# A change to a kernel

A Trainium2 kernel in raw Bass. Each change is traced through the code before it is run; then its result is given, and at the end why.

## The inputs

From the reference program:

~~~python
kernel_name = 'mk_decoder_postln_d2_seqx_r4_d4b7d4'
~~~

The reference program's inputs, by name, type and shape:

~~~text
x: float32 [2, 1024, 256]
ctx_1024: float32 [2, 154, 256]
L0_attn_Wqkv: float32 [768, 256]
L0_attn_Wout: float32 [256, 256]
L0_ffn_W_r: float32 [256, 256]
L0_ffn_W_k: float32 [256, 256]
L0_ffn_W_v: float32 [256, 256]
L0_ffn_mu_r: float32 [256]
L0_ffn_mu_k: float32 [256]
L1_attn_gate_W: float32 [2304, 256]
L1_attn_value_W: float32 [256, 256]
L1_attn_gamma: float32 [256]
L1_attn_beta: float32 [256]
L1_ffn_input_patterns: float32 [2048, 256]
L1_ffn_process_input_weights: float32 [1024, 2048]
L1_ffn_process_values: float32 [1024, 128]
L1_ffn_output_input_weights: float32 [2048, 128]
L1_ffn_output_patterns: float32 [2048, 256]
~~~

## The kernel

This version passes the check below. Parts that the changes do not touch are left out, as marked.

~~~python
from contextlib import ExitStack
import concourse.bass as bass
# ... lines 3 to 8 stand in the diff
P = 128
SHIFTS = (0, -32, -16, -4, -1, 1, 4, 16, 32)
HALO = 32
BIG = 1e30
EPS = 1e-5
def decoder(nc, x, ctx_in, w_qkv, w_out, w_r, w_k, w_v, mu_r, mu_k, gate_w, value_w, gamma, beta,
            in_pat, proc_w, proc_v, out_w, out_pat, out, wave_d, wave_r, upto=99):
    B, L, D = x.shape
    TOK = B * L
    NT = TOK // P
    NG = 4
    G = TOK // NG
    TB = L // P
# ... lines 22 to 31 left out
    NIN, NPROC, NOUT, DPV = in_pat.shape[0], proc_w.shape[0], out_w.shape[0], proc_v.shape[1]
    KIN, KPROC, KOUT = max(NIN // 8, 64), max(NPROC // 8, 32), max(NOUT // 8, 64)
    with ExitStack() as top:
        block_stack = ExitStack()
        def sb(stack, name, shape, dt=F32):
            return stack.enter_context(nc.sbuf_tensor(name, shape, dt))
        def sem(name):
            return top.enter_context(nc.semaphore(name))
        X = sb(top, "X", [P, NT, D])
        XT = [sb(top, f"XT{i}", [P, 2, TOK]) for i in range(2)]
        ident = sb(top, "ident", [P, P])
        ones = sb(top, "ones", [P, P])
        nhalf = sb(top, "nhalf", [P, 4])
        bigt = sb(top, "bigt", [P, C * B * T * W // P // 8])
        res = sb(top, "res", [P, 2, 4, D])
# ... lines 47 to 50 left out
        ctxA = [sb(top, f"ctxA{b}", [P, D]) for b in range(B)]
        ctxB = [sb(top, f"ctxB{b}", [P, D]) for b in range(B)]
        ctxBB = sb(top, "ctxBB", [P, D])
# ... lines 54 to 59 left out
        wsT = sb(a_mem, "wsT", [P, 5, 2, D])
# ... lines 61 to 78 left out
        oT = sb(at_mem, "oT", [P, 2, TOK])
# ... lines 80 to 118 left out
        w_mem.close()
        p_mem = ExitStack()
        tmpa = sb(p_mem, "tmpa", [P, L])
# ... lines 122 to 156 stand in the diff
        M = [PS[:, 2 + i, :] for i in range(6)]
        ld_wq, ld_ws, ld_wg, ld_ctx, ld_vec = (sem(n) for n in ("ld_wq", "ld_ws", "ld_wg", "ld_ctx", "ld_vec"))
        ld_x = [sem(f"ld_x{g}") for g in range(NG)]
        consts = sem("consts")
        tp_done, tp_out = sem("tp_done"), sem("tp_out")
        dv = sem("dv")
        q_mm, q_sb, k_mm, k_sb, v_mm, v_sb = (sem(n) for n in ("q_mm", "q_sb", "k_mm", "k_sb", "v_mm", "v_sb"))
        s_mm, s_sub, w_exp, nd_mm, o_sb = (sem(n) for n in ("s_mm", "s_sub", "w_exp", "nd_mm", "o_sb"))
        par_ok = sem("par_ok")
        NL = range(1, 7)
        pm = [None] + [sem(f"pm{n}") for n in NL]
        rs = [None] + [sem(f"rs{n}") for n in NL]
        vr = [None] + [sem(f"vr{n}") for n in NL]
        sd = [None] + [sem(f"sd{n}") for n in NL]
        xo = [None] + [sem(f"xo{n}") for n in NL]
# ... lines 172 to 174 left out
        vv_mm, vv_sb, halo, g_mm, g_sig, g_mul, acc_sb, at_mm, at_rd = (
            sem(n) for n in ("vv_mm", "vv_sb", "halo", "g_mm", "g_sig", "g_mul", "acc_sb", "at_mm", "at_rd"))
        wt_half, k_free, c_zero, big_ok = sem("wt_half"), sem("k_free"), sem("c_zero"), sem("big_ok")
        a_ok, sq_sb, c2_sb, d_mm, d_max, d_rt, dw_fill, big_st, dw_st, dw_ld = (
            sem(n) for n in ("a_ok", "sq_sb", "c2_sb", "d_mm", "d_max", "d_rt", "dw_fill", "big_st", "dw_st", "dw_ld"))
        w_init, w_min, w_row, w_edge = (sem(n) for n in ("w_init", "w_min", "w_row", "w_edge"))
        rw_st = [sem(f"rw_st{i}") for i in range(-(-T // 16))]
        rrA_ld, rrB_ld, pad_ok, z_ok, io_f, z_mm, p_ok = (
            sem(n) for n in ("rrA_ld", "rrB_ld", "pad_ok", "z_ok", "io_f", "z_mm", "p_ok"))
        chased = [sem(f"chased{b}") for b in range(B)]
# ... lines 185 to 194 stand in the diff
        TP_E = TP_X1 + NT
        TP_X2 = TP_E + NT
# ... lines 197 to 206 stand in the diff
            n = min(T, t0 + STEP) - t0
            STORES[t0] = 2 * B if (t0 + 1) % RING + n > RING else B
        def stored(eng, t):
            eng.wait_ge(rw_st[t // STEP], 16 * STORES[t // STEP * STEP])
        block = block_stack.enter_context(nc.Block())
        def rows(w):
            return w.rearrange("(r p) c -> p r c", p=P)
        @block.sync
        def _(sp):
# ... lines 216 to 248 left out
            for b in range(B):
# ... lines 250 to 252 left out
                sp.dma_start(skewed(wave_d, b, P, SB_), chunks(Drow[32 * b:32 * b + SB_, 2, :])).then_inc(dw_st, 16)
            sp.wait_ge(dw_st, 64)
            sp.wait_ge(dw_fill, 1)
# ... lines 256 to 261 stand in the diff
                sp.wait_ge(w_row, t1)
                for b in range(B):
                    s0 = (t0 + 1) % RING
# ... lines 265 to 270 left out
                if t0 < tA <= t1:
# ... lines 272 to 274 left out
                    for b in range(B):
                        sp.dma_start(chunks(Rc[:, b, 1:L + 1]), skewed(wave_r, b, 0, P)).then_inc(rrA_ld, 16)
                        sp.dma_start(chunks(Rp[1:P, b, 1:L + 1]), skewed(wave_r, b, 0, P - 1)).then_inc(rrA_ld, 16)
            for s0 in range(0, T, STEP):
                sp.wait_ge(rw_st[s0 // STEP], 16 * STORES[s0])
            for b in range(B):
                q0 = 32 * b
                sp.dma_start(chunks(Rc[q0:q0 + SB_, 2, 1:L + 1]), skewed(wave_r, b, P, SB_)).then_inc(rrB_ld, 16)
                sp.dma_start(chunks(Rp[q0:q0 + SB_, 2, 1:L + 1]), skewed(wave_r, b, P - 1, SB_)).then_inc(rrB_ld, 16)
            if upto <= 5:
                sp.wait_ge(xo[5], NT)
# ... lines 286 to 294 stand in the diff
                if n >= 3:
                    sp.wait_ge(pw_used, n - 2)
                sp.dma_start(pwt[:, n % 3, :], rows(proc_w)[:, n % NP_, :]).then_inc(ld_pw[n % 3], 16)
            for g in range(NG):
                sp.wait_ge(xo[6], 4 * g + 4)
                sp.dma_start(ot[:, 4 * g:4 * g + 4, :], X[:, 4 * g:4 * g + 4, :]).then_inc(out_st, 16)
            sp.wait_ge(out_st, 16 * NG)
# ... lines 302 to 313 left out
        def _(pool):
# ... lines 315 to 352 left out
            nc.gpsimd.iota(Zi[0:1, 0:2, :], pattern=[[1, 2 * L]], base=0, channel_multiplier=0).then_inc(io_f, 1)
            nc.gpsimd.memset(zrow[:, :, S:S + 1], float(2 * (L - 1))).then_inc(io_f, 1)
# ... lines 355 to 359 left out
            for g in range(NG):
                inv_std(vr[5], sd[5], g)
# ... lines 362 to 373 stand in the diff
        @block.scalar
        def _(act):
            def pair(i):
                return TP[i % 2][:, 0:2 * P].rearrange("p (k c) -> p k c", k=2)
            def tp_copy(i, dst, n=P):
                act.wait_ge(tp_done, i + 1)
                nc.scalar.copy(dst, pair(i)[:, :, 0:n]).then_inc(tp_out, 1)
            def x_copy(first, buf, t):
                tp_copy(first + t, XT[buf][:, :, P * t:P * t + P])
# ... lines 383 to 403 left out
            for t in range(NT + 2):
                if t < NT:
# ... lines 406 to 408 left out
                    nc.scalar.activation(Et[:, t % 4, :], M[4 + t % 2][:, 0:S], ACT.Exp, scale=float(D) ** -0.5,
                                         bias=nmx[:, t:t + 1], accum_out=ssum[:, t:t + 1]).then_inc(l_exp, 1)
# ... lines 411 to 434 left out
            for u in range(8):
                c, g = u // NG, u % NG
                act.wait_ge(vv_mm, u + 1)
                c0 = HALO + (g % 2) * G
# ... lines 439 to 446 left out
            for t in range(NT):
                x_copy(TP_X4, 0, t)
                if t % 4 == 3:
                    g = t // 4
                    act.wait_ge(tp_out, TP_X4 + t + 1)
                    for k in range(2):
                        nc.scalar.activation(XT[1][:, k, G * g:G * g + G], XT[0][:, k, G * g:G * g + G], ACT.Square).then_inc(sq_sb, 1)
            for u in range(2 * NG):
                g, r = u // 2, u % 2
                b, h = g // 2, g % 2
                act.wait_ge(d_max, u + 1)
# ... lines 458 to 498 stand in the diff
                if i >= 2:
                    pe.wait_ge(tp_out, i - 1)
                nc.tensor.transpose(TP[i % 2][0:lo.shape[1], 0:n], lo, ident[0:n, 0:n])
                nc.tensor.transpose(TP[i % 2][0:hi.shape[1], P:P + n], hi, ident[0:n, 0:n]).then_inc(tp_done, 1)
            def turn_tile(i, src, n=P):
                turn(i, src[:, 0:P], src[:, P:2 * P], n)
            def accumulate(dst, parts, sem_=None):
                for i, (a, b_) in enumerate(parts):
                    last = nc.tensor.matmul(dst, a, b_, start=i == 0, stop=i == len(parts) - 1)
                if sem_ is not None:
                    last.then_inc(sem_, 1)
# ... lines 510 to 549 left out
            for q in range(9):
# ... lines 551 to 558 left out
                if q >= 1:
# ... lines 560 to 562 left out
                    for j in range(4):
# ... lines 564 to 568 left out
                        last = nc.tensor.matmul(M[5][r, :], halves[:, :, :].rearrange("p h d -> p (h d)"),
                                                Wx[:, u % 8, :], start=True, stop=True)
                    last.then_inc(nd_mm, 1)
                    side_jobs(q - 1)
            for t in range(NT):
                pe.wait_ge(o_sb, 2 * (t // 4) + 2)
# ... lines 575 to 581 stand in the diff
                for t in range(NT):
                    pe.wait_ge(xo[n], t + 1)
                    turn_tile(first + t, X[:, t, :])
            turn_x(TP_X1, 1)
            for t in range(NT + 3):
                if t < NT:
                    pe.wait_ge(tp_out, TP_X1 + t + 1)
# ... lines 589 to 640 left out
            def turn_mixed(g):
                pe.wait_ge(acc_sb, 2 * g + 2)
                pe.wait_ge(at_rd, 4 * g) if g else None
                for j in range(4):
                    for c in range(2):
                        c0 = 256 * (j % 2) + P * c
                        last = nc.tensor.transpose(M[4 + j // 2][:, c0:c0 + P], acc[:, g % 2, c, P * j:P * j + P], ident[:, :])
# ... lines 648 to 663 left out
            pe.wait_ge(tp_out, TP_X4 + NT)
            for u in range(2 * NG):
# ... lines 666 to 668 left out
                if u >= 4:
                    pe.wait_ge(d_max, u - 3)
                q0, n = (0, P) if r == 0 else (32 * b, SB_)
                cols = slice(0, P) if r == 0 else slice(P, S)
# ... lines 673 to 678 stand in the diff
                for n, (i0, cnt_) in enumerate(((0, P), (P, SB_))):
                    q0 = 0 if n == 0 else 32 * b
                    for e in range(2):
                        last = nc.tensor.matmul(M[b][q0:q0 + cnt_, 2 * n + e:2 * n + e + 1], zrow[:, b, i0 + e:i0 + e + cnt_],
                                                ones[0:1, 0:1], start=True, stop=True)
                last.then_inc(z_mm, 1)
            for t in range(NT):
                b, c0 = t // TB, P * (t % TB)
                pe.wait_ge(p_ok, 2 * b + 2)
# ... lines 688 to 744 stand in the diff
            def tick(ins):
                ins.then_inc(dv, 1)
                steps[0] += 1
            def settle(but=0):
                dve.wait_ge(dv, steps[0] - but)
# ... lines 750 to 758 left out
            def norm(n, g, summed):
                if g >= 2:
                    dve.wait_ge(xo[n], 4 * g - 4)
                elif g == 0 and n >= 2:
                    dve.wait_ge(xo[n - 1], NT)
                for j in range(4):
                    summed(4 * g + j, res[:, g % 2, j, :]).then_inc(rs[n], 1)
                dve.wait_ge(rs[n], 4 * g + 4)
                moments(lambda j: res[:, g % 2, j, :], vr[n], g)
            def apply(n, g):
                dve.wait_ge(sd[n], g + 1)
                for j in range(4):
                    t = 4 * g + j
                    V.tensor_scalar(X[:, t, :], res[:, g % 2, j, :], mv[:, t, 0:1], rstd[:, t:t + 1],
                                    ALU.subtract, ALU.mult).then_inc(xo[n], 1)
            def plus_x(n):
                def summed(t, dst):
                    dve.wait_ge(pm[n], t + 1)
                    return V.tensor_tensor(dst, M[t % 4][:, 0:D], X[:, t, :], ALU.add)
                return summed
# ... lines 779 to 821 left out
            for g in range(NG):
                norm(1, g, plus_x(1))
                if g:
                    apply(1, g - 1)
            apply(1, NG - 1)
            if upto < 2:
                return
            for t in range(NT):
                dve.wait_ge(l_mm, t + 1)
                tick(V.tensor_reduce(mx[:, t:t + 1], M[4 + t % 2][:, 0:S], AX.X, ALU.max))
# ... lines 832 to 838 stand in the diff
                        tick(V.reciprocal(rsum[:, s:s + 1], ssum[:, s:s + 1]))
                        settle()
                        return V.scalar_tensor_tensor(out=dst, in0=M[s % 4][:, 0:D], scalar=rsum[:, s:s + 1], in1=X[:, s, :], op0=ALU.mult, op1=ALU.add)
                    norm(2, g, summed)
                    if g:
                        apply(2, g - 1)
# ... lines 845 to 853 left out
            for n in range(2):
                for b in range(B):
                    dve.wait_ge(tp_out, TP_X2 + TB * b + TB)
                    c0 = L * b
# ... lines 858 to 862 left out
                    for k in range(2):
                        dst = (mixT if n == 0 else XT[0])[:, k, c0:c0 + L]
# ... lines 865 to 908 left out
            for g in range(NG):
                b, h = g // 2, g % 2
                for c in range(2):
                    for n in range(NSH):
# ... lines 913 to 915 left out
                        dst = acc[:, g % 2, c, :] if n == 0 else pr[:, u % 4, :]
# ... lines 917 to 923 left out
                    V.tensor_tensor(acc[:, g % 2, c, :], acc[:, g % 2, c, :], pr[:, u % 4, :], ALU.add).then_inc(acc_sb, 1)
                    if c == 0 and g >= 1:
                        mixed_norm(g - 1)
            mixed_norm(NG - 1)
            if upto < 5:
                return
# ... lines 930 to 936 stand in the diff
                settle()
            tick(V.scalar_tensor_tensor(out=adump[:, :], in0=ctxBB[:, :], scalar=1.0, in1=ctxBB[:, :], op0=ALU.mult, op1=ALU.mult,
                                        accum_out=aa[:, 2:3]))
            settle()
            V.memset(Mw[:, :, :], 0.0).then_inc(c2_sb, 2)
            for u in range(2 * NG):
# ... lines 943 to 972 left out
            for n, k in enumerate((2, 0, 1)):
# ... lines 974 to 979 left out
                settle()
                tick(V.tensor_tensor(tmpa[:, :], tmpa[:, :], tmpb[:, :], ALU.mult))
                settle()
                if n:
                    dve.wait_ge(z_ok, n)
# ... lines 985 to 990 stand in the diff
                tick(V.tensor_copy(zcol[32 * b:32 * b + SB_, 2 + b, :], M[b][32 * b:32 * b + SB_, 2:4]))
                settle()
                for k in (b, 2 + b):
                    if b or k > 1:
                        dve.wait_ge(p_ok, 2 * b + (1 if k > 1 else 0))
                    tick(V.tensor_scalar(tmpa[:, :], iota2[:, :], zcol[:, k, 0:1], None, ALU.is_ge))
                    settle()
# ... lines 998 to 1083 stand in the diff
        "L1_ffn_process_input_weights", "L1_ffn_process_values", "L1_ffn_output_input_weights", "L1_ffn_output_patterns"]
def build(nc, arrays_of, upto=99):
    args = [nc.dram_tensor(f"in_{n}", a.shape, F32, kind="ExternalInput").ap() for n, a in arrays_of.items()]
    out = nc.dram_tensor("out_0", arrays_of["x"].shape, F32, kind="ExternalOutput").ap()
# ... lines 1088 to 1100 left out
~~~

## The check

Each version is built for the chip and then run in the instruction-level simulator with its race detector on. The run must end, and the outputs must be finite and agree with the reference within bounds. A version can fail by a data race, a semaphore race, a deadlock, NaN or inf, wrong values, a read of memory that it has not written, or a refusal by the build. The simulator fills memory that was never written with NaN and refuses most reads of bytes that still belong to an earlier tile. The race detector takes semaphore waits and drains, with what follows from them, as order. Queue order serves between TensorE's matmuls and transposes, except in the row-tile case below; on another engine it does not order a compute instruction's write after an earlier compute instruction's read, whatever the distance. It also counts as data races, when nothing orders them, two engines on one PSUM bank and 32-partition quadrant, reads included; two matmuls from different row tiles of one tiling mode into one bank and quadrant; and two Pool instructions in which different Q7 cores both read or both write the same 16 partitions, the cores being counted from each operand's start partition. A wait on an engine's compute instruction covers its earlier compute instructions. Most reads of SBUF or PSUM bytes last written under another tensor's name are refused, padding included.

## Change 1, to the kernel above

~~~diff
--- before.py
+++ after.py
@@ -3,6 +3,7 @@
 from concourse import mybir
 F32 = mybir.dt.float32
 I32 = mybir.dt.int32
+BF16 = mybir.dt.bfloat16
 ALU = mybir.AluOpType
 ACT = mybir.ActivationFunctionType
 AX = mybir.AxisListType
@@ -122,35 +123,38 @@
         tmpb = sb(p_mem, "tmpb", [P, L])
         Zf = sb(p_mem, "Zf", [P, L])
         Pm = sb(p_mem, "Pm", [P, 4, L])
+        owT = sb(p_mem, "owT", [P, NOUT])
+        pv = sb(p_mem, "pv", [P, NPROC // P, DPV])
+        op = sb(p_mem, "op", [P, NOUT // P, D])
+        pwt = sb(p_mem, "pwt", [P, 3, NIN])
         p_mem.close()
         b_mem.close()
+        ipraw = XT[1][:, :, :].rearrange("p k t -> p (k t)").rearrange("p (r c) -> p r c", c=D)
+        ipT = XT[0]
+        owraw = res[:, :, :, :].rearrange("p a j c -> p (a j c)").rearrange("p (r c) -> p r c", c=DPV)
         c_mem = ExitStack()
-        ipraw = sb(c_mem, "ipraw", [P, NIN // P, D])
-        ipT = sb(c_mem, "ipT", [P, 2, NIN])
-        owraw = sb(c_mem, "owraw", [P, NOUT // P, DPV])
-        owT = sb(c_mem, "owT", [P, NOUT])
-        pv = sb(c_mem, "pv", [P, NPROC // P, DPV])
-        op = sb(c_mem, "op", [P, NOUT // P, D])
-        acts = sb(c_mem, "acts", [P, B, 16])
-        lt = sb(c_mem, "lt", [P, P])
-        gt = sb(c_mem, "gt", [P, P])
-        row = sb(c_mem, "row", [P, NIN])
-        dg = sb(c_mem, "dg", [P, 2, 4, P])
-        ddump = sb(c_mem, "ddump", [P, 2, 2, P])
-        mact = sb(c_mem, "mact", [P, 16])
+        acts = sb(c_mem, "acts", [P, B, 16, 2])
+        mact = sb(c_mem, "mact", [P, B, 16])
+        before = sb(c_mem, "before", [P, P])
+        after = sb(c_mem, "after", [P, P])
+        ones_h = sb(c_mem, "ones_h", [P, P], BF16)
+        row = sb(c_mem, "row", [P, B, NIN])
+        row2 = sb(c_mem, "row2", [P, NPROC])
+        krow = sb(c_mem, "krow", [P, NIN])
+        CR = 4
+        less = sb(c_mem, "less", [P, CR, NIN], BF16)
+        tied = sb(c_mem, "tied", [P, CR, P], BF16)
+        cdump = sb(c_mem, "cdump", [P, 2, NIN], BF16)
+        cnt = sb(c_mem, "cnt", [P, 3, NPROC // P])
+        msk = sb(c_mem, "msk", [P, NPROC // P])
         wt = sb(c_mem, "wt", [P, 8])
-        cdump = sb(c_mem, "cdump", [P, 2, NIN])
-        cnt = sb(c_mem, "cnt", [P, 4, 16])
-        rank = sb(c_mem, "rank", [P, 2, 16])
-        msk = sb(c_mem, "msk", [P, 16])
+        pacc = sb(c_mem, "pacc", [P, 8])
+        pact = sb(c_mem, "pact", [P, 8])
+        pex = sb(c_mem, "pex", [P, 8])
+        sc = sb(c_mem, "sc", [P, 4])
+        agg = sb(c_mem, "agg", [P, 1])
+        oact = sb(c_mem, "oact", [P, B, 16])
         kept = sb(c_mem, "kept", [P, 16])
-        pwt = sb(c_mem, "pwt", [P, 3, NIN])
-        pacc = sb(c_mem, "pacc", [P, 8])
-        pact = sb(c_mem, "pact", [P, 16])
-        pex = sb(c_mem, "pex", [P, 8])
-        sc = sb(c_mem, "sc", [P, 8])
-        agg = sb(c_mem, "agg", [P, 1])
-        oact = sb(c_mem, "oact", [P, 16])
         c_mem.close()
         PS = top.enter_context(nc.psum_tensor("PS", [P, 8, 512], F32))
         TP = [PS[:, i, :] for i in range(2)]
@@ -185,10 +189,11 @@
         ld_ip, ld_ow, ld_pv, ld_op = sem("ld_ip"), sem("ld_ow"), sem("ld_pv"), sem("ld_op")
         ld_pw = [sem(f"ld_pw{i}") for i in range(3)]
         pw_used = sem("pw_used")
-        a_mm, a_gelu, dg_ok, bc_mm, bc_out, p_pre, p_act, c_ok = (
-            sem(n) for n in ("a_mm", "a_gelu", "dg_ok", "bc_mm", "bc_out", "p_pre", "p_act", "c_ok"))
-        e_arg, e_ok, wt_ok, tot_mm, agg_ok, oa_mm, oa_act, ko_ok, f_mm = (
-            sem(n) for n in ("e_arg", "e_ok", "wt_ok", "tot_mm", "agg_ok", "oa_mm", "oa_act", "ko_ok", "f_mm"))
+        ow_t, ow_sb, a_mm, a_gelu, m_ok, bc_mm, bc_out, row2_free, kept_ok = (
+            sem(n) for n in ("ow_t", "ow_sb", "a_mm", "a_gelu", "m_ok", "bc_mm", "bc_out", "row2_free", "kept_ok"))
+        cmp_ok, rank_mm, p_pre, p_act, c_ok, e_arg, e_ok, wt_ok, tot_mm, agg_ok, oa_mm, oa_act, kc_mm, ko_ok, f_mm = (
+            sem(n) for n in ("cmp_ok", "rank_mm", "p_pre", "p_act", "c_ok", "e_arg", "e_ok", "wt_ok", "tot_mm", "agg_ok",
+                             "oa_mm", "oa_act", "kc_mm", "ko_ok", "f_mm"))
         out_st = sem("out_st")
         TP_WQ, TP_X0, TP_CTX, TP_WS, TP_WG = 0, 6, 22, 26, 36
         TP_X1 = TP_WG + 2 * NSH
@@ -197,10 +202,30 @@
         TP_X3 = TP_X2 + NT
         TP_X4 = TP_X3 + NT
         TP_IP = TP_X4 + NT
-        TP_OW = TP_IP + NIN // P
-        TP_X5 = TP_OW + NOUT // P // 2
+        TP_X5 = TP_IP + NIN // P
         SIDE = [range(0, 4), range(4, 9), range(9, 14), range(14, 19), range(19, 24), range(24, 28), range(28, 32), range(0)]
         NP_ = NPROC // P
+        NQ = NIN // P
+        assert NOUT == NIN
+        def items(g):
+            return [("new", 4 * g + j) for j in range(4)] + [("old", h) for h in range(g)]
+        ITEMS = [(g, it) for g in range(4) for it in items(g)]
+        OPS = [4 if kind == "old" else 2 if q % 4 == 3 else 3 for _, (kind, q) in ITEMS]
+        ROWS = ([("in", 0, g) for g in range(4)] + [("in", 1, g) for g in range(3)] + [("proc", 0, g) for g in range(2)]
+                + [("in", 1, 3)] + [("out", 0, g) for g in range(4)] + [("proc", 1, g) for g in range(2)]
+                + [("out", 1, g) for g in range(4)])
+        BEHIND = {u: [] for u in range(B * NQ)}
+        BEHIND[0] += [("turn", t) for t in range(TB, TB + 4)]
+        BEHIND[2] += [("turn", t) for t in range(TB + 4, NT)]
+        for n, (b, g) in enumerate((b, g) for b in range(B) for g in range(4)):
+            if 4 * n + 5 < B * NQ:
+                BEHIND[4 * n + 5].append(("row", ("in", b, g)))
+                todo = [("rank", b, i) for i, (g_, _) in enumerate(ITEMS) if g_ == g]
+                for k in range(4):
+                    part = todo[2 * k:2 * k + 2]
+                    BEHIND.setdefault(4 * n + 6 + k, [])
+                    BEHIND[4 * n + 6 + k] += part
+        PROC_AT = 29
         STEP = 16
         STORES = {}
         for t0 in range(0, T, STEP):
@@ -256,6 +281,10 @@
             for b in range(B):
                 sp.dma_start(Dw[32 * b + 1:32 * b + 1 + C, :, :].rearrange("p t w -> p (t w)"),
                              wave_d[b * C:(b + 1) * C].rearrange("p t w -> p (t w)")).then_inc(dw_ld, 16)
+            sp.wait_ge(d_mm, 2 * NG)
+            sp.dma_start(ipraw, rows(in_pat)).then_inc(ld_ip, 16)
+            sp.wait_ge(xo[4], NT)
+            sp.dma_start(owraw, rows(out_w)).then_inc(ld_ow, 16)
             tA = P + SKEW * (C - 1)
             for t0 in list(range(0, T, STEP)):
                 t1 = min(T, t0 + STEP)
@@ -286,9 +315,6 @@
                 sp.dma_start(ot, X[:, :, :]).then_inc(out_st, 16)
                 sp.wait_ge(out_st, 16)
                 return
-            sp.wait_ge(pm[5], NT)
-            sp.dma_start(ipraw[:, :, :], rows(in_pat)).then_inc(ld_ip, 16)
-            sp.dma_start(owraw[:, :, :], rows(out_w)).then_inc(ld_ow, 16)
             sp.dma_start(pv[:, :, :], rows(proc_v)).then_inc(ld_pv, 16)
             sp.dma_start(op[:, :, :], rows(out_pat)).then_inc(ld_op, 16)
             for n in range(B * NP_):
@@ -362,12 +388,13 @@
             if upto < 6:
                 return
             pool.wait_ge(pm[5], NT)
-            nc.gpsimd.memset(lt[:, :], 1.0).then_inc(c_ok, 1)
-            nc.gpsimd.memset(gt[:, :], 1.0).then_inc(c_ok, 1)
-            pool.wait_ge(c_ok, 2)
-            nc.gpsimd.affine_select(out=lt[:, :], in_=lt[:, :], compare_op=ALU.is_gt, fill=0.0, base=0,
+            nc.gpsimd.memset(before[:, :], 1.0).then_inc(c_ok, 1)
+            nc.gpsimd.memset(after[:, :], 1.0).then_inc(c_ok, 1)
+            nc.gpsimd.memset(ones_h[:, :], 1.0).then_inc(c_ok, 1)
+            pool.wait_ge(c_ok, 3)
+            nc.gpsimd.affine_select(out=before[:, :], in_=before[:, :], compare_op=ALU.is_gt, fill=0.0, base=0,
                                     pattern=[[-1, P]], channel_multiplier=1).then_inc(c_ok, 1)
-            nc.gpsimd.affine_select(out=gt[:, :], in_=gt[:, :], compare_op=ALU.is_gt, fill=0.0, base=0,
+            nc.gpsimd.affine_select(out=after[:, :], in_=after[:, :], compare_op=ALU.is_gt, fill=0.0, base=0,
                                     pattern=[[1, P]], channel_multiplier=-1).then_inc(c_ok, 1)
             for g in range(NG):
                 inv_std(vr[6], sd[6], g)
@@ -458,41 +485,61 @@
                 q0, n = (0, P) if r == 0 else (32 * b, SB_)
                 dst = Drow[q0:q0 + n, b if r == 0 else 2, G * h:G * h + G]
                 nc.scalar.activation(dst, dst, ACT.Sqrt).then_inc(d_rt, 1)
+            for r in range(NIN // P):
+                tp_copy(TP_IP + r, ipT[:, :, P * r:P * r + P])
             act.wait_ge(io_f, 5)
             walk_back(act, nc.scalar.copy, 0)
             if upto < 6:
                 return
-            for r in range(NIN // P):
-                tp_copy(TP_IP + r, ipT[:, :, P * r:P * r + P])
-            for r in range(NOUT // P // 2):
-                tp_copy(TP_OW + r, owT[:, 2 * P * r:2 * P * r + 2 * P].rearrange("p (k c) -> p k c", k=2))
-            for t in range(NT):
+            for t in range(TB):
                 x_copy(TP_X5, 1, t)
-            for u in range(B * 16):
-                act.wait_ge(a_mm, u + 1)
-                both = PS[:, 2 + 2 * (u % 2):4 + 2 * (u % 2), :]
-                nc.scalar.activation(both, both, ACT.Gelu,
-                                     accum_out=acts[:, u // 16, u % 16:u % 16 + 1]).then_inc(a_gelu, 1)
-            def spread_copy(base, n):
-                for i in range(n):
-                    act.wait_ge(bc_mm, base + i + 1)
-                    nc.scalar.copy(row[:, 512 * i:512 * i + 512], M[(base + i) % 2]).then_inc(bc_out, 1)
-            for b in range(B):
-                o = 14 * b
-                act.wait_ge(k_free, 4 * b) if b else None
-                spread_copy(o, 4)
-                act.wait_ge(k_free, 4 * b + 1)
-                spread_copy(o + 4, 4)
+            def row_copy(what):
+                s = ROWS.index(what)
+                kind, b, g = what
+                act.wait_ge(bc_mm, s + 1)
+                if kind == "out":
+                    act.wait_ge(kept_ok, b + 1)
+                if kind == "proc" and b:
+                    act.wait_ge(row2_free, b)
+                dst = row2[:, 512 * g:512 * g + 512] if kind == "proc" else row[:, b, 512 * g:512 * g + 512]
+                nc.scalar.copy(dst, TP[0]).then_inc(bc_out, 1)
+            def proc_gelu(b):
                 act.wait_ge(p_pre, b + 1)
-                nc.scalar.activation(pact[:, 0:NP_], pacc[:, :], ACT.Gelu).then_inc(p_act, 1)
-                act.wait_ge(k_free, 4 * b + 2)
-                spread_copy(o + 8, 2)
+                nc.scalar.activation(pact[:, :], pacc[:, :], ACT.Gelu).then_inc(p_act, 1)
+            def behind(job):
+                if job[0] == "turn":
+                    x_copy(TP_X5, 1, job[1])
+                elif job[0] == "row":
+                    row_copy(job[1])
+            def proc_exp(b):
                 act.wait_ge(e_arg, b + 1)
-                nc.scalar.activation(pex[:, :], pact[:, 0:NP_], ACT.Exp, bias=sc[:, 1:2]).then_inc(e_ok, 1)
+                nc.scalar.activation(pex[:, :], pact[:, :], ACT.Exp, bias=sc[:, 1:2]).then_inc(e_ok, 1)
+            def out_gelu(b):
                 act.wait_ge(oa_mm, b + 1)
-                nc.scalar.activation(oact[:, :], M[2][:, 0:16], ACT.Gelu).then_inc(oa_act, 1)
-                act.wait_ge(k_free, 4 * b + 3)
-                spread_copy(o + 10, 4)
+                nc.scalar.activation(oact[:, b, :], TP[1][:, 16:16 + NQ], ACT.Gelu).then_inc(oa_act, 1)
+            for u in range(B * NQ):
+                b, q = u // NQ, u % NQ
+                for h in range(2):
+                    act.wait_ge(a_mm, 2 * u + h + 1)
+                    nc.scalar.activation(M[h], M[h], ACT.Gelu, accum_out=acts[:, b, q, h:h + 1]).then_inc(a_gelu, 1)
+                for job in BEHIND[u]:
+                    behind(job)
+                if u == PROC_AT:
+                    proc_gelu(0)
+                    for g in range(2):
+                        row_copy(("proc", 0, g))
+            row_copy(("in", 1, 3))
+            proc_exp(0)
+            out_gelu(0)
+            for g in range(4):
+                row_copy(("out", 0, g))
+            proc_gelu(1)
+            for g in range(2):
+                row_copy(("proc", 1, g))
+            proc_exp(1)
+            out_gelu(1)
+            for g in range(4):
+                row_copy(("out", 1, g))
         @block.tensor
         def _(pe):
             def turn(i, lo, hi, n=P):
@@ -575,7 +622,7 @@
                 pe.wait_ge(s_sub, 32)
                 if t >= 4:
                     pe.wait_ge(rs[1], t - 3)
-                accumulate(M[t % 4][:, 0:D], [(XT[0][:, k, P * t:P * t + P] if False else oT[:, k, P * t:P * t + P], wsT[:, 0, k, :]) for k in range(2)], pm[1])
+                accumulate(M[t % 4][:, 0:D], [(oT[:, k, P * t:P * t + P], wsT[:, 0, k, :]) for k in range(2)], pm[1])
             if upto < 2:
                 return
             def turn_x(first, n):
@@ -673,6 +720,15 @@
                 accumulate(M[u % 4][q0:q0 + n, :],
                            [(ctx2[b][:, k, cols], XT[0][:, k, G * g:G * g + G]) for k in range(2)]
                            + [(ones[:, 0:n], XT[1][:, k, G * g:G * g + G]) for k in range(2)], d_mm)
+            pe.wait_ge(ld_ip, 16)
+            for r in range(NIN // P):
+                turn_tile(TP_IP + r, ipraw[:, r, :])
+            pe.wait_ge(ld_ow, 16)
+            pe.wait_ge(d_max, 2 * NG)
+            for k in range(4):
+                for j in range(4):
+                    last = nc.tensor.transpose(M[2 + k][:, P * j:P * j + P], owraw[:, 4 * k + j, :], ident[:, :])
+                last.then_inc(ow_t, 1)
             for b in range(B):
                 pe.wait_ge(chased[b], S)
                 pe.wait_ge(io_f, 3)
@@ -688,57 +744,126 @@
                 if t >= 4:
                     pe.wait_ge(rs[5], t - 3)
                 else:
-                    pe.wait_ge(p_ok, 4)
-                accumulate(M[t % 4][:, 0:D], [(Pm[:, b, c0:c0 + P], ctxA[b][:, :]), (Pm[:, 2 + b, c0:c0 + P], ctxBB[:, :])], pm[5])
+                    pe.wait_ge(ow_sb, 4)
+                accumulate(M[2 + t % 4][:, 0:D], [(Pm[:, b, c0:c0 + P], ctxA[b][:, :]), (Pm[:, 2 + b, c0:c0 + P], ctxBB[:, :])], pm[5])
             if upto < 6:
                 return
-            pe.wait_ge(ld_ip, 16)
-            for r in range(NIN // P):
-                turn_tile(TP_IP + r, ipraw[:, r, :])
-            pe.wait_ge(ld_ow, 16)
-            for r in range(NOUT // P // 2):
-                turn(TP_OW + r, owraw[:, 2 * r, :], owraw[:, 2 * r + 1, :])
-            turn_x(TP_X5, 5)
-            pe.wait_ge(tp_out, TP_X5 + NT)
-            for u in range(B * 16):
-                b, q = u // 16, u % 16
-                if u >= 2:
-                    pe.wait_ge(a_gelu, u - 1)
-                for h in range(2):
-                    accumulate(M[2 * (u % 2) + h], [(ipT[:, k, P * q:P * q + P], XT[1][:, k, L * b + G * h:L * b + G * h + G]) for k in range(2)],
-                               a_mm if h else None)
-            pe.wait_ge(a_gelu, B * 16)
-            def spread(base, n):
-                for i in range(n):
-                    pe.wait_ge(dg_ok, 4 * (base + i + 1))
-                    if base + i >= 2:
-                        pe.wait_ge(bc_out, base + i - 1)
+            def turn_x5(t):
+                pe.wait_ge(xo[5], t + 1)
+                turn_tile(TP_X5 + t, X[:, t, :])
+            for t in range(TB):
+                turn_x5(t)
+            def make_row(what):
+                s = ROWS.index(what)
+                kind, b, g = what
+                if kind == "in":
+                    pe.wait_ge(m_ok, 4 * b + g + 1)
+                    vals = mact[:, b, :]
+                elif kind == "proc":
+                    pe.wait_ge(p_act, b + 1)
+                    vals = pact[:, :]
+                else:
+                    pe.wait_ge(oa_act, b + 1)
+                    vals = oact[:, b, :]
+                if s:
+                    pe.wait_ge(bc_out, s)
+                else:
+                    pe.wait_ge(tp_out, TP_X5 + NT)
+                for j in range(4):
+                    v = vals[:, 4 * g + j:4 * g + j + 1]
+                    last = nc.tensor.transpose(TP[0][:, P * j:P * j + P],
+                                               bass.AP(tensor=v.tensor, offset=v.offset, ap=[v.ap[0], [0, P]]), ident[:, :])
+                last.then_inc(bc_mm, 1)
+            def rank(c, i):
+                g, (kind, q) = ITEMS[i]
+                n = len(ITEMS) * c + i
+                pe.wait_ge(cmp_ok, sum(OPS) * c + sum(OPS[:i + 1]))
+                if i == 0:
+                    if c:
+                        pe.wait_ge(kept_ok, c)
+                    else:
+                        pe.wait_ge(rs[5], NT)
+                        pe.wait_ge(c_ok, 5)
+                if kind == "new":
+                    for k in range(g + 1):
+                        nc.tensor.matmul(M[2 + k], ones_h[:, :], less[:, n % CR, 512 * k:512 * k + 512],
+                                         start=q == 4 * k, stop=q == NQ - 1 and k < g)
+                    last = nc.tensor.matmul(M[2 + g][:, P * (q % 4):P * (q % 4) + P], ones_h[:, :], tied[:, n % CR, :],
+                                            start=False, stop=False)
+                else:
                     for j in range(4):
-                        last = nc.tensor.matmul(M[(base + i) % 2][:, P * j:P * j + P], ones[:, :], dg[:, (base + i) % 2, j, :], start=True, stop=True)
-                    last.then_inc(bc_mm, 1)
-            pe.wait_ge(ld_pv, 16)
-            pe.wait_ge(ld_op, 16)
-            for b in range(B):
-                o = 14 * b
-                spread(o, 4)
-                spread(o + 4, 4)
-                spread(o + 8, 2)
+                        last = nc.tensor.matmul(M[2 + g], ones_h[:, :], less[:, n % CR, 512 * j:512 * j + 512],
+                                                start=False, stop=j == 3 and i == len(ITEMS) - 1)
+                last.then_inc(rank_mm, 1)
+            def behind(job):
+                if job[0] == "turn":
+                    turn_x5(job[1])
+                elif job[0] == "row":
+                    make_row(job[1])
+                else:
+                    rank(job[1], job[2])
+            def aggregate(b):
                 pe.wait_ge(wt_ok, b + 1)
-                nc.tensor.matmul(M[3][:, 0:NP_], ones[:, :], wt[:, :], start=True, stop=True)
+                if b:
+                    pe.wait_ge(ko_ok, b)
+                nc.tensor.matmul(TP[1][:, 0:NP_], ones[:, :], wt[:, :], start=True, stop=True)
                 for r in range(NP_):
-                    last = nc.tensor.matmul(M[4][:, 0:1], pv[:, r, :], wt[:, r:r + 1], start=r == 0, stop=r == NP_ - 1)
+                    last = nc.tensor.matmul(TP[1][:, 8:9], pv[:, r, :], wt[:, r:r + 1], start=r == 0, stop=r == NP_ - 1)
                 last.then_inc(tot_mm, 1)
                 pe.wait_ge(agg_ok, b + 1)
-                for q in range(16):
-                    last = nc.tensor.matmul(M[2][:, q:q + 1], owT[:, P * q:P * q + P], agg[:, :], start=True, stop=True)
+                for q in range(NQ):
+                    last = nc.tensor.matmul(TP[1][:, 16 + q:17 + q], owT[:, P * q:P * q + P], agg[:, :], start=True, stop=True)
                 last.then_inc(oa_mm, 1)
-                spread(o + 10, 4)
+            def rank_group(c, g):
+                for i, (g_, _) in enumerate(ITEMS):
+                    if g_ == g:
+                        rank(c, i)
+            def output(b):
+                pe.wait_ge(kept_ok, 2 + b + 1)
+                for q in range(NQ):
+                    last = nc.tensor.transpose(TP[1][:, 32 + q:33 + q], krow[0:1, P * q:P * q + P], ident[0:1, 0:1])
+                last.then_inc(kc_mm, 1)
                 pe.wait_ge(ko_ok, b + 1)
-                for q in range(16):
+                for q in range(NQ):
                     a = kept[:, q:q + 1]
-                    last = nc.tensor.matmul(M[5][:, 256 * b:256 * b + 256], bass.AP(tensor=a.tensor, offset=a.offset, ap=[a.ap[0], [0, P]]),
-                                            op[:, q, :], start=q == 0, stop=q == 15)
+                    last = nc.tensor.matmul(M[b][:, 0:D], bass.AP(tensor=a.tensor, offset=a.offset, ap=[a.ap[0], [0, P]]),
+                                            op[:, q, :], start=q == 0, stop=q == NQ - 1)
                 last.then_inc(f_mm, 1)
+            for u in range(B * NQ):
+                b, q = u // NQ, u % NQ
+                if q == 0:
+                    pe.wait_ge(tp_out, TP_X5 + TB * b + TB)
+                for h in range(2):
+                    if u:
+                        pe.wait_ge(a_gelu, 2 * u + h - 1)
+                    accumulate(M[h], [(ipT[:, k, P * q:P * q + P], XT[1][:, k, L * b + G * h:L * b + G * h + G]) for k in range(2)], a_mm)
+                for job in BEHIND[u]:
+                    behind(job)
+                if u == PROC_AT:
+                    for g in range(2):
+                        make_row(("proc", 0, g))
+            for u in range(B * NQ, max(BEHIND) + 1):
+                for job in BEHIND[u]:
+                    behind(job)
+            pe.wait_ge(a_gelu, 2 * B * NQ)
+            make_row(("in", 1, 3))
+            rank_group(1, 3)
+            pe.wait_ge(ld_pv, 16)
+            aggregate(0)
+            for g in range(4):
+                make_row(("out", 0, g))
+            for g in range(4):
+                rank_group(2, g)
+            for g in range(2):
+                make_row(("proc", 1, g))
+            pe.wait_ge(ld_op, 16)
+            output(0)
+            aggregate(1)
+            for g in range(4):
+                make_row(("out", 1, g))
+            for g in range(4):
+                rank_group(3, g)
+            output(1)
         @block.vector
         def _(dve):
             steps = [0]
@@ -832,7 +957,6 @@
                 settle()
                 V.tensor_scalar(nmx[:, t:t + 1], mx[:, t:t + 1], -float(D) ** -0.5, None, ALU.mult).then_inc(l_mx, 1)
                 if t % 4 == 3 and t >= 7:
-                    softened(t // 4 - 1, dve, V, tick, settle, norm, apply) if False else None
                     g = t // 4 - 1
                     def summed(s, dst):
                         dve.wait_ge(pm[2], s + 1)
@@ -930,7 +1054,6 @@
             for b in range(B):
                 tick(V.tensor_scalar(ctx2[b][:, :, :], ctxT[b][:, :, :], -2.0, None, ALU.mult))
                 settle()
-                V.engine_nop().then_inc(c2_sb, 1) if False else None
             for b in range(B):
                 tick(V.scalar_tensor_tensor(out=adump[:, :], in0=ctxA[b][:, :], scalar=1.0, in1=ctxA[b][:, :], op0=ALU.mult, op1=ALU.mult,
                                             accum_out=aa[:, b:b + 1]))
@@ -985,6 +1108,12 @@
                 tick(V.tensor_tensor_scan(Zf[:, :], tmpa[:, :], tmpa[:, :], 0.0, ALU.max, ALU.max))
                 settle()
                 V.tensor_copy(Zi[:, k, :], Zf[:, :]).then_inc(z_ok, 1)
+            def warped(t, dst):
+                dve.wait_ge(pm[5], t + 1)
+                return V.tensor_tensor(dst, M[2 + t % 4][:, 0:D], X[:, t, :], ALU.add)
+            for k in range(4):
+                dve.wait_ge(ow_t, k + 1)
+                V.tensor_copy(owT[:, 512 * k:512 * k + 512], M[2 + k]).then_inc(ow_sb, 1)
             for b in range(B):
                 dve.wait_ge(z_mm, b + 1)
                 tick(V.tensor_copy(zcol[:, b, :], M[b][:, 0:2]))
@@ -998,86 +1127,133 @@
                     V.scalar_tensor_tensor(out=Pm[:, k, :], in0=iota2[:, :], scalar=zcol[:, k, 1:2], in1=tmpa[:, :],
                                            op0=ALU.is_le, op1=ALU.mult).then_inc(p_ok, 1)
             for g in range(NG):
-                norm(5, g, plus_x(5))
+                norm(5, g, warped)
                 if g:
                     apply(5, g - 1)
             apply(5, NG - 1)
             if upto < 6:
                 return
-            dve.wait_ge(c_ok, 4)
-            dve.wait_ge(a_gelu, B * 16)
-            def spread_diag(base, vals, n):
-                for i in range(n):
-                    if base + i >= 2:
-                        dve.wait_ge(bc_mm, base + i - 1)
-                    for j in range(4):
-                        V.tensor_scalar(dg[:, (base + i) % 2, j, :], ident[:, :], vals[:, 4 * i + j:4 * i + j + 1], None, ALU.mult).then_inc(dg_ok, 1)
-            def choose(vals, Q, K, base):
-                spread_diag(base, vals, Q // 4)
-                tick(V.memset(cnt[:, :, :], 0.0))
-                settle()
-                dve.wait_ge(bc_out, base + Q // 4)
-                for q in range(Q):
-                    v, c0, c1 = vals[:, q:q + 1], P * q, P * q + P
-                    settle(4 if q else 0)
-                    if q:
-                        tick(V.tensor_scalar(cdump[:, q % 2, 0:c0], row[:, 0:c0], v, 0.0, ALU.is_ge, ALU.add, accum_out=cnt[:, 0, q:q + 1]))
-                    if q < Q - 1:
-                        tick(V.tensor_scalar(cdump[:, q % 2, c1:P * Q], row[:, c1:P * Q], v, 0.0, ALU.is_gt, ALU.add, accum_out=cnt[:, 1, q:q + 1]))
-                    tick(V.scalar_tensor_tensor(out=ddump[:, q % 2, 0, :], in0=row[:, c0:c1], scalar=v, in1=lt[:, :], op0=ALU.is_ge, op1=ALU.mult, accum_out=cnt[:, 2, q:q + 1]))
-                    tick(V.scalar_tensor_tensor(out=ddump[:, q % 2, 1, :], in0=row[:, c0:c1], scalar=v, in1=gt[:, :], op0=ALU.is_gt, op1=ALU.mult, accum_out=cnt[:, 3, q:q + 1]))
-                settle()
-                tick(V.tensor_tensor(rank[:, 0, 0:Q], cnt[:, 0, 0:Q], cnt[:, 1, 0:Q], ALU.add))
-                tick(V.tensor_tensor(rank[:, 1, 0:Q], cnt[:, 2, 0:Q], cnt[:, 3, 0:Q], ALU.add))
-                settle()
-                tick(V.tensor_tensor(rank[:, 0, 0:Q], rank[:, 0, 0:Q], rank[:, 1, 0:Q], ALU.add))
-                settle()
-                tick(V.tensor_scalar(msk[:, 0:Q], rank[:, 0, 0:Q], float(K), None, ALU.is_lt))
-                settle()
-            for b in range(B):
-                o = 14 * b
-                tick(V.tensor_scalar(mact[:, :], acts[:, b, :], 1.0 / L, None, ALU.mult))
-                settle()
-                choose(mact, 16, KIN, o)
-                tick(V.tensor_tensor(kept[:, :], mact[:, :], msk[:, :], ALU.mult))
-                settle()
-                V.memset(sc[:, 7:8], 0.0).then_inc(k_free, 1)
-                spread_diag(o + 4, kept, 4)
-                dve.wait_ge(bc_out, o + 8)
-                for r in range(NP_):
+            dve.wait_ge(c_ok, 5)
+            made = [0]
+            def compare(vals, r, g):
+                for kind, q in items(g):
+                    slot = made[0] % CR
+                    if made[0] >= CR:
+                        dve.wait_ge(rank_mm, made[0] - CR + 1)
+                    if kind == "new":
+                        v, c0, c1, c2 = vals[:, q:q + 1], P * q, P * q + P, 512 * (g + 1)
+                        V.tensor_scalar(less[:, slot, 0:c1], r[:, 0:c1], v, None, ALU.is_lt).then_inc(cmp_ok, 1)
+                        if c1 < c2:
+                            V.tensor_scalar(less[:, slot, c1:c2], r[:, c1:c2], v, None, ALU.is_le).then_inc(cmp_ok, 1)
+                        V.scalar_tensor_tensor(out=tied[:, slot, :], in0=r[:, c0:c1], scalar=v, in1=after[:, :],
+                                               op0=ALU.is_equal, op1=ALU.mult).then_inc(cmp_ok, 1)
+                    else:
+                        for j in range(4):
+                            V.tensor_scalar(less[:, slot, 512 * j:512 * j + 512], r[:, 512 * g:512 * g + 512],
+                                            vals[:, 4 * q + j:4 * q + j + 1], None, ALU.is_le).then_inc(cmp_ok, 1)
+                    made[0] += 1
+            def row_ready(what):
+                dve.wait_ge(bc_out, ROWS.index(what) + 1)
+            def inputs(b, g):
+                mean(b, g)
+                row_ready(("in", b, g))
+                compare(mact[:, b, :], row[:, b, :], g)
+            def mean(b, g):
+                dve.wait_ge(a_gelu, 2 * (NQ * b + 4 * g + 4))
+                m = mact[:, b, 4 * g:4 * g + 4]
+                tick(V.tensor_tensor(m, acts[:, b, 4 * g:4 * g + 4, 0], acts[:, b, 4 * g:4 * g + 4, 1], ALU.add))
+                settle()
+                V.tensor_scalar(m, m, 1.0 / L, None, ALU.mult).then_inc(m_ok, 1)
+                dve.wait_ge(m_ok, 4 * b + g + 1)
+            def keep(c, b, n, K):
+                dve.wait_ge(rank_mm, len(ITEMS) * (c + 1))
+                V.scalar_tensor_tensor(out=krow[0:n, :], in0=PS[0:n, 4:8, :].rearrange("p a b -> p (a b)"), scalar=float(K),
+                                       in1=row[0:n, b, :], op0=ALU.is_lt, op1=ALU.mult).then_inc(kept_ok, 1)
+                dve.wait_ge(kept_ok, c + 1)
+            def process(b, parts):
+                for r in parts:
                     n = NP_ * b + r
                     dve.wait_ge(ld_pw[n % 3], 16 * (n // 3 + 1))
                     if n >= 2:
                         dve.wait_ge(pw_used, n - 1)
-                    V.scalar_tensor_tensor(out=cdump[:, r % 2, :], in0=pwt[:, n % 3, :], scalar=1.0, in1=row[:, :], op0=ALU.mult, op1=ALU.mult,
+                    if r == 0 and b:
+                        dve.wait_ge(p_act, b)
+                    V.scalar_tensor_tensor(out=cdump[:, r % 2, :], in0=pwt[:, n % 3, :], scalar=1.0, in1=krow[:, :], op0=ALU.mult, op1=ALU.mult,
                                            accum_out=pacc[:, r:r + 1]).then_inc(pw_used, 1)
-                dve.wait_ge(pw_used, NP_ * (b + 1))
-                V.memset(sc[:, 7:8], 0.0).then_inc(p_pre, 1)
-                V.memset(sc[:, 6:7], 0.0).then_inc(k_free, 1)
+                    if r == NP_ - 1:
+                        dve.wait_ge(pw_used, n + 1)
+                        V.memset(sc[:, 3:4], 0.0).then_inc(p_pre, 1)
+            def weigh(b):
                 dve.wait_ge(p_act, b + 1)
-                choose(pact, NP_, KPROC, o + 8)
-                tick(V.tensor_reduce(sc[:, 0:1], row[:, 0:NPROC], AX.X, ALU.max))
-                settle()
+                tick(V.memset(cnt[:, :, :], 0.0))
+                settle()
+                row_ready(("proc", b, 1))
+                for q in range(NP_):
+                    v, c0, c1 = pact[:, q:q + 1], P * q, P * q + P
+                    settle(3 if q else 0)
+                    if q:
+                        tick(V.tensor_scalar(cdump[:, q % 2, 0:c0], row2[:, 0:c0], v, 0.0, ALU.is_ge, ALU.add, accum_out=cnt[:, 0, q:q + 1]))
+                    tick(V.tensor_scalar(cdump[:, q % 2, c0:NPROC], row2[:, c0:NPROC], v, 0.0, ALU.is_gt, ALU.add, accum_out=cnt[:, 1, q:q + 1]))
+                    tick(V.scalar_tensor_tensor(out=cdump[:, q % 2, NPROC:NPROC + P], in0=row2[:, c0:c1], scalar=v, in1=before[:, :],
+                                                op0=ALU.is_equal, op1=ALU.mult, accum_out=cnt[:, 2, q:q + 1]))
+                V.tensor_reduce(sc[:, 0:1], row2[:, :], AX.X, ALU.max).then_inc(row2_free, 1)
+                dve.wait_ge(row2_free, b + 1)
                 V.tensor_scalar(sc[:, 1:2], sc[:, 0:1], -1.0, None, ALU.mult).then_inc(e_arg, 1)
+                settle()
+                tick(V.tensor_tensor(cnt[:, 0, :], cnt[:, 0, :], cnt[:, 1, :], ALU.add))
+                settle()
+                tick(V.tensor_tensor(cnt[:, 0, :], cnt[:, 0, :], cnt[:, 2, :], ALU.add))
+                settle()
+                tick(V.tensor_scalar(msk[:, :], cnt[:, 0, :], float(KPROC), None, ALU.is_lt))
+                settle()
+            def weights(b):
                 dve.wait_ge(e_ok, b + 1)
-                V.tensor_tensor(wt[:, :], pex[:, :], msk[:, 0:NP_], ALU.mult).then_inc(wt_ok, 1)
+                V.tensor_tensor(wt[:, :], pex[:, :], msk[:, :], ALU.mult).then_inc(wt_ok, 1)
+            def aggregate(b):
                 dve.wait_ge(tot_mm, b + 1)
-                tick(V.tensor_reduce(sc[:, 2:3], M[3][:, 0:NP_], AX.X, ALU.add))
-                settle()
-                tick(V.reciprocal(sc[:, 3:4], sc[:, 2:3]))
-                settle()
-                V.tensor_scalar(agg[:, :], M[4][:, 0:1], sc[:, 3:4], None, ALU.mult).then_inc(agg_ok, 1)
-                V.memset(sc[:, 5:6], 0.0).then_inc(k_free, 1)
-                dve.wait_ge(oa_act, b + 1)
-                choose(oact, 16, KOUT, o + 10)
-                V.tensor_tensor(kept[:, :], oact[:, :], msk[:, :], ALU.mult).then_inc(ko_ok, 1)
-                V.memset(sc[:, 4:5], 0.0).then_inc(k_free, 1)
+                tick(V.tensor_reduce(sc[:, 2:3], TP[1][:, 0:NP_], AX.X, ALU.add))
+                settle()
+                tick(V.reciprocal(sc[:, 2:3], sc[:, 2:3]))
+                settle()
+                V.tensor_scalar(agg[:, :], TP[1][:, 8:9], sc[:, 2:3], None, ALU.mult).then_inc(agg_ok, 1)
+            def outputs(b):
+                for g in range(4):
+                    row_ready(("out", b, g))
+                    compare(oact[:, b, :], row[:, b, :], g)
+                keep(2 + b, b, 1, KOUT)
+                dve.wait_ge(kc_mm, b + 1)
+                V.tensor_copy(kept[:, :], TP[1][:, 32:32 + NQ]).then_inc(ko_ok, 1)
+            def last_norm(b):
                 dve.wait_ge(f_mm, b + 1)
-                def patterned(t, dst):
-                    return V.tensor_tensor(dst, M[5][:, 256 * b:256 * b + 256], X[:, t, :], ALU.add)
                 for g in (2 * b, 2 * b + 1):
-                    norm(6, g, patterned)
-                    apply(6, g)
+                    norm(6, g, lambda t, dst: V.tensor_tensor(dst, M[b][:, 0:D], X[:, t, :], ALU.add))
+                    if g % 2:
+                        apply(6, g - 1)
+                apply(6, 2 * b + 1)
+            for g in range(4):
+                inputs(0, g)
+            keep(0, 0, P, KIN)
+            process(0, range(0, 4))
+            inputs(1, 0)
+            process(0, range(4, NP_))
+            inputs(1, 1)
+            inputs(1, 2)
+            weigh(0)
+            inputs(1, 3)
+            weights(0)
+            dve.wait_ge(pw_used, NP_)
+            keep(1, 1, P, KIN)
+            process(1, range(2))
+            aggregate(0)
+            process(1, range(2, NP_))
+            dve.wait_ge(pw_used, 2 * NP_)
+            outputs(0)
+            weigh(1)
+            weights(1)
+            aggregate(1)
+            last_norm(0)
+            outputs(1)
+            last_norm(1)
         block_stack.close()
 _INS = ["x", "ctx_1024", "L0_attn_Wqkv", "L0_attn_Wout", "L0_ffn_W_r", "L0_ffn_W_k", "L0_ffn_W_v", "L0_ffn_mu_r",
         "L0_ffn_mu_k", "L1_attn_gate_W", "L1_attn_value_W", "L1_attn_gamma", "L1_attn_beta", "L1_ffn_input_patterns",
~~~

### Trace

1. Hunks in order.
 - BF16 is added.
 - owT, pv, op and pwt move into `p_mem`. ipraw becomes a view of XT[1], ipT becomes XT[0], and owraw becomes a view of `res`. `c_mem` is rebuilt with row [P,2,2048], row2, krow, and bf16 `less`, `tied`, `cdump`.
 - Semaphores are renamed and added. ROWS, ITEMS, OPS and BEHIND are new.
 - SP loads ipraw after `d_mm` 8 and owraw after `xo[4]`. `sp.wait_ge(pm[5], NT)` goes.
 - Pool adds `ones_h`, so c_ok totals 5.
 - ACT copies ipT earlier. Gelu is done per half bank, and rows are copied out of TP[0].
 - PE transposes out_w into M[2..5], moves the layer 5 product to `M[2 + t % 4]`, and ranks by matmul.
 - DVE compares instead of counting, and keeps straight from PSUM.

2. Sizes. 32 units (B*NQ) and the two-batch, 16-tile layout give TOK = NIN = 2048, D = 256, NP_ = 8. XT[1] holds 4096 floats per partition, and 16*256 = 4096. `res` holds 2*4*256 = 2048 = 16*128. The views keep the tensor names XT1 and res, so the rule about another tensor's name is not met.

3. Is XT[1] overwritten by the ipraw DMA while still read? Its readers are the distance matmuls, and `sp.wait_ge(d_mm, 2 * NG)` covers all eight. XT[0] is rewritten by ACT after its loop of `act.wait_ge(d_max, u + 1)` up to 8, which implies the same matmuls. Later x_copy into XT[1] waits tp_done of a transpose issued after every ipraw transpose. The Trainium skill says TensorE matmuls complete in program order, so this holds.

4. `res`: owraw lands after `xo[4]` = 16, so layer 4 has applied all of it. DVE next writes res in norm(5), after `dve.wait_ge(ow_t, k + 1)` for k = 0..3. All 16 owraw transposes are then done.

5. Banks in the walk. The out_w transposes go to banks 4..7 after d_max 8; z uses banks 2 and 3. DVE reads banks 4..7 while PE may write z in 2 and 3, which are different banks. Layer 5 tiles 0..3 wait ow_sb 4, later ones `rs[5]` t-3. The dropped p_ok 4 protected the banks of z, which layer 5 no longer uses. M[0], first written by the input product, follows xo[5], so DVE has read z.

6. The removed pm[5] wait on SP now lets pv, op and pwt land right after the Rc/Rp loads. These buffers lie where `w_mem` was closed. Could a live `w_mem` tensor be hit? SP has waited w_row up to T and every rw_st, so the scan is finished. The declarations of Rc, Rp and other late buffers are left out; no printed line places them in those bytes. Likewise `c_mem` (about 56 KiB) starts at the base of b_mem, and its reach over `owT` depends on unseen sizes. Neither can be called a fault from the printed lines.

7. Schedule of units. BEHIND puts row in00 at 5 and ranks of 4 items at 6,7; in01 at 9 and 5 items at 10..12; in02 at 13; in03 at 17 and 7 items at 18..21; in10 at 21 after the last rank; in11 at 25; in12 at 29, then proc 0; 6 items at 30..32. PE order and ACT order both match ROWS, including in13 after proc 0, then out 0, proc 1, out 1.

8. Deadlock? At u=5 PE waits m_ok 1; DVE needs a_gelu 8, units 0..3, already issued. At 21 m_ok 5 needs a_gelu 40 (units to 19) and keep(0) needs rank_mm 22, all issued by then. At 25: a_gelu 48, units to 23. At 29: 56, units to 27, and compare(1,1) needs rank_mm at most 27, issued at 26. PROC_AT needs p_pre 1, which DVE gave before inputs(1,1). The cycle does not form.

9. Gelu banks: PE waits `2 * u + h - 1`. For u=1, h=0 that is 1, the gelu on M[0] of u=0; for u=31, h=1 it is 62, the gelu of unit 30, half 1. Correct.

10. Compare ring, CR=4: item 4 waits rank_mm 1, item 21 waits 18. OPS is 3,3,3,2 for new items and 4 for old: when q%4==3, c1 = c2 and the middle operation is skipped. So cmp_ok per ranking is 44 + 24 = 68 on both sides.

11. Accumulation flags. For q = 4g the matmul into M[2+g] starts; banks k < g continue. The tied matmul and old items use start=False. Each bank has one group open, so no first matmul clears another group's bits. Before the next ranking `pe.wait_ge(kept_ok, c)` orders the read of banks 4..7.

12. Arithmetic. Sources count against targets with a smaller value; equal later targets use is_le, and the own block adds is_equal times `after` (target > source). Old items cover later groups with is_le. These are integer counts, exact in fp32 PSUM from bf16 zeros and ones. Row transposes of a stride-0 column give row[p, 128q+c] = vals[c, q], the order wanted.

13. TP[1]: DVE reads columns 0..8 after tot_mm while PE waits agg_ok; ACT reads 16..31 while PE waits oa_act in make_row; kc columns are read before `ko_ok`. Aggregate(1) waits ko_ok 1. No two engines meet in bank 1.

14. Same-engine overwrites.
 - pact: proc_gelu(1) after exp(0) is ordered through e_ok, DVE and p_pre 2. row2 waits row2_free.
 - krow is rewritten after pw_used 8, pw_used 16, then kc_mm 1.
 - cdump in weigh: `settle(3)` leaves only iteration q-1 outstanding, in the other slot. row for "out" waits kept_ok.
 - msk and wt are rewritten after tot_mm 1; agg after tot_mm 2, later than the reads in PE order.

15. Last part: output(0) writes bank 2, output(1) bank 3, after a_gelu 64. norm(6,2) waits xo[6] 4 and norm(6,3) waits 8; applies 0 and 1 were issued. f_mm orders each read.

16. Operand rules: keep has one PSUM input and one SBUF input; Pool touches SBUF only; the bf16 matmul has two bf16 operands. process writes bf16 cdump but accumulates into fp32 pacc. The Trainium skill gives fp32 internal compute for VectorE and does not say whether the sum precedes the rounding; this is a residual risk for values.

17. No fault follows from the printed lines. The riskiest new accesses are the early pv/op/pwt loads, closed on the scan side by the rw_st waits, and the reuse of banks 4..7, closed by kept_ok. The forecast is a pass, with doubt left by unseen memory layout and the bf16 dump.

Verdict before the run: it passes the check (chance of passing: 77 in 100).

### Result

The version passed the check.

## Why change 1 passed

A near version deadlocked:

~~~text
DeadlockException: Deadlock detected!
simulate(): machine quiescent with 17 timeline(s) still parked — deadlock:
  core 0 I-10103: parked on SemWait { wait: SyncWait { sync_type: semaphore, id: 226, ant_name: Some("m_ok"), wait_mode: sem_ge_imm, wait_value: Some(8), wait_reg: None }, receive_overhead_ns: 12 }
  core 0 I-13601: parked on SemWait { wait: SyncWait { sync_type: semaphore, id: 237, ant_name: Some("e_ok"), wait_mode: sem_ge_imm, wait_value: Some(1), wait_reg: None }, receive_overhead_ns: 7 }
[cut]
~~~

From that version to this one:

~~~diff
--- before.py
+++ after.py
@@ -1207,4 +1207,5 @@
                 tick(V.tensor_scalar(msk[:, :], cnt[:, 0, :], float(KPROC), None, ALU.is_lt))
                 settle()
+            def weights(b):
                 dve.wait_ge(e_ok, b + 1)
                 V.tensor_tensor(wt[:, :], pex[:, :], msk[:, :], ALU.mult).then_inc(wt_ok, 1)
@@ -1240,11 +1241,14 @@
             weigh(0)
             inputs(1, 3)
-            aggregate(0)
+            weights(0)
             dve.wait_ge(pw_used, NP_)
             keep(1, 1, P, KIN)
-            process(1, range(NP_))
+            process(1, range(2))
+            aggregate(0)
+            process(1, range(2, NP_))
             dve.wait_ge(pw_used, 2 * NP_)
             outputs(0)
             weigh(1)
+            weights(1)
             aggregate(1)
             last_norm(0)
~~~

The weak place is the order of `weigh(0)`, `inputs(1, 3)` and `weights(0)` on VectorE. On ScalarE, `row_copy(("in", 1, 3))` stands before `proc_exp(0)`, so the exponential that raises `e_ok` waits for that row. On TensorE, `make_row(("in", 1, 3))` waits `m_ok` for 4*1 + 3 + 1 = 8, and only VectorE's `inputs(1, 3)` raises it there.

In the near version `dve.wait_ge(e_ok, b + 1)` still ended `weigh`, so `weigh(0)` waited for `e_ok` 1 before `inputs(1, 3)`. That closes a ring: VectorE on `e_ok`, ScalarE on `bc_mm`, TensorE on `m_ok`. The message shows both ends, I-10103 on `m_ok` 8 (likely TensorE) and I-13601 on `e_ok` 1 (likely VectorE); the ScalarE wait is in the cut part, if anywhere.

Here `def weights(b):` splits that wait off and `weights(0)` follows `inputs(1, 3)`. `mean(1, 3)` needs only `a_gelu` 64, which comes before the row copy. The rule is from the code: each engine's program meets its waits in order. Batch 1 may keep `weigh(1)` and `weights(1)` together, because ScalarE reaches `proc_exp(1)` directly after the two process rows that `weigh(1)` needs. Moving `aggregate(0)` behind `process(1, range(2))` does not bear on the ring.

On a chip. No chip run of this version is shown, and a pass in the simulator leaves that open.

The trace in hindsight. The forecast was right, but the deciding place went untested. Step 8 stops at u=29 and says "The cycle does not form"; the tail, where `m_ok` 8 meets `e_ok` 1, was not run by hand. Step 7 did note that the last input row follows process row 0, and step 14 named `e_ok` for `pact` only.

Step 1 is false in "DVE compares instead of counting": `weigh` still counts into `cnt` with `accum_out`. It is also false in "Gelu is done per half bank": each new activation covers `M[h]`, a whole 512-column bank, where the old one took the two banks of `both`. The other numbers recount: 22 items, 68 `cmp_ok` per ranking, waits 1 and 62 at the gelu banks.

Step 6 rested on left-out declarations. The pass settles those doubts, and the bf16 `cdump` doubt of step 16, for the simulator and its bounds only.

To carry over. When work is interleaved across engines, follow each engine's list of waits through the tail after the main loop, and check that a result waited for early does not stand, on its producer, behind a job that needs the waiter's later work.
